# A change to a kernel

A Trainium2 kernel in raw Bass. Each change is traced through the code before it is run; then its result is given, and at the end why.

## The inputs

The reference program's inputs, by name, type and shape:

~~~text
x: float32 [1, 2048, 256]
ctx_2048: float32 [1, 1601, 512]
mask_S_fk1: float32 [2048]
mask_S_fk0: float32 [2048]
L0_xattn_Wq: float32 [256, 1024]
L0_xattn_Wk: float32 [512, 1024]
L0_xattn_Wv: float32 [512, 1024]
L0_xattn_Wo: float32 [1024, 256]
L0_xattn_bo: float32 [256]
L0_xattn_token_indices_A: int32 [2]
L0_xattn_token_indices_B: int32 [2]
L1_xattn_wq: float32 [256, 256]
L1_xattn_wk: float32 [512, 64]
L1_xattn_wv: float32 [512, 64]
L1_xattn_wo: float32 [256, 256]
L1_xattn_norm_w: float32 [256]
L2_xattn_Wq: float32 [256, 1024]
L2_xattn_Wk: float32 [512, 1024]
L2_xattn_Wv: float32 [512, 1024]
L2_xattn_Wo: float32 [1024, 256]
L2_xattn_bo: float32 [256]
L2_xattn_token_indices_A: int32 [2]
L2_xattn_token_indices_B: int32 [2]
L3_xattn_Wq: float32 [256, 1024]
L3_xattn_Wk: float32 [512, 1024]
L3_xattn_Wv: float32 [512, 1024]
L3_xattn_Wo: float32 [1024, 256]
L3_xattn_bo: float32 [256]
L3_xattn_token_indices_A: int32 [2]
L3_xattn_token_indices_B: int32 [2]
~~~

## The kernel

This version passes the check below. Parts that the changes do not touch are left out, as marked.

~~~python
from contextlib import ExitStack
import numpy as np
import concourse.bass as bass
from concourse import mybir
from concourse.alu_op_type import AluOpType as ALU
F32 = mybir.dt.float32
F32R = mybir.dt.float32r
I32 = mybir.dt.int32
ACT = mybir.ActivationFunctionType
AX = mybir.AxisListType
P128 = 128
BIG, HEADS, D = 3, 16, 64
GROUPS, D1 = 4, 16
ROUNDS = HEADS // GROUPS
NQ, NK, C, CC = 2048, 1601, 256, 512
PAIRS = HEADS // 2
QT, KT = NQ // P128, -(-NK // P128)
KREST = NK - (KT - 1) * P128
KP = NK + 1
KCH = [(0, 402), (402, 400), (802, 400), (1202, 400)]
JQ = NQ // 512
CT, CCT = C // P128, CC // P128
SUNITS = QT * len(KCH)
# ... lines 24 to 28 left out
MROW = 3 * QD + D1
NP = 7
HU = KT * JQ
# ... lines 32 to 38 stand in the diff
GSTEPS = range(0, KT - 2)
def rows_of(t):
    return KREST if t == KT - 1 else P128
def words(ap):
    return ap.bitcast(F32)
def part(n, j, parts=4):
    return range(n * j // parts, n * (j + 1) // parts)
# ... lines 46 to 52 left out
def s_tiles(h, g, u):
    if g >= ROW_STEP:
        v = u + (JQ * len(PV[ROW_STEP + 1]) if g > ROW_STEP else 0)
        return 2, (part(SUNITS, v, HU) if h + 2 < HEADS else range(0))
    v = JQ * sum(len(PV[i + 1]) for i in range(g)) + u
    if h + 1 >= HEADS:
# ... lines 59 to 66 stand in the diff
    return None
def takes_row(h, g, u):
    return g == ROW_STEP and u == 0 and h + 1 < HEADS
# ... lines 70 to 77 left out
def g_s_units(t):
# ... lines 79 to 81 left out
    return list(range(a * SUNITS // len(GSTEPS), (a + 1) * SUNITS // len(GSTEPS)))
def ring_order():
    out = []
    for l in range(BIG):
# ... lines 86 to 92 stand in the diff
                    if takes_row(h, g, u):
                        out.append(("m", first + h + 1, 0))
                    if o_item(h, g, u) is not None:
                        out.append(("o", l * PAIRS + (h - 3) // 2, o_item(h, g, u)))
                    ahead, tiles = s_tiles(h, g, u)
                    out += [("s", first + h + ahead, i) for i in tiles]
                if takes_sums(h, g):
                    out += [("z", first + h - 1, c) for c in range(2)]
        out += [("z", first + HEADS - 1, c) for c in range(2)]
# ... lines 102 to 105 left out
DVE_AT = {}
for _k in RING:
    if _k[0] != "z":
        DVE_AT[_k] = len(DVE_AT) + 1
# ... lines 110 to 112 left out
    for qd in range(QUADS):
# ... lines 114 to 118 left out
def attention_layers(nc, a):
    with ExitStack() as ctx:
        base = 16512
        def at(name, shape, offset, dt=F32):
            return nc.alloc_sbuf_tensor_at(name, shape, dt, offset=offset)
        def sem(name):
            return ctx.enter_context(nc.semaphore(name))
# ... lines 126 to 142 left out
        xacc = at("xacc", [128, CT, NQ], o)
# ... lines 144 to 147 left out
        QS = [at(f"QS{b}", [128, NQ], o + 8192 * b, F32R) for b in range(3)]
# ... lines 149 to 151 left out
        KS = [at(f"KS{b}", [128, KP], o + 6432 * b, F32R) for b in range(3)]
        o += 3 * 6432
        gwq = at("gwq", [128, CT, 128], o - 6432)
        gwo = at("gwo", [128, C], o - 6432 + 1024)
        KX = [at(f"KX{b}", [128, KP], o + 6432 * b, F32R) for b in range(2)]
        o += 2 * 6432
# ... lines 158 to 163 stand in the diff
        x_out = at("x_out", [128, QT, C], o)
        rawQ = at("rawQ", [128, NQ], o + 32768)
        o += 8192 * NP
        acc = [at(f"acc{b}", [128, JQ, 512], o + 8192 * b) for b in range(2)]
        wqh = at("wqh", [128, PAIRS, CT, 128], o, F32R)
# ... lines 169 to 177 stand in the diff
        Zs = at("Zs", [128, 2, 512], o + 4096)
        R = at("R", [128, 2, 512], o + 8192)
        o += 12288
        wo = [at(f"wo{b}", [128, C], o + 1024 * b) for b in range(2)]
        o += 2048
        o = main
        ch = at("ch", [128, CCT, KP], o, F32R)
# ... lines 185 to 200 stand in the diff
        bias_l = at("bias_l", [2, NQ], o + 16384, F32R)
        o += 26624
        wk_raw = [at(f"wk_raw{b}", [128, CCT, 128], o + 2048 * b) for b in range(2)]
# ... lines 204 to 218 stand in the diff
        GR = R[:, 0, :]
        dK = dram("k_parts", (BIG * PAIRS, 2, 2, D, KP))
        dKG = dram("gk_parts", (2, 128, KP))
        dV = dram("v_tiles", (BIG * PAIRS, 128, KT, 128))
        dWq = dram("wq_parts", (BIG, 2, 128, PAIRS, CT, 128))
        dQ = dram("q_parts", (BIG * PAIRS, 2, 128, NQ))
        dExt = dram("key_rows", (BIG, NROWS, KP))
        dBias = dram("bias_rows", (2, 2, NQ))
        def bank(name):
            return ctx.enter_context(nc.psum_tensor(name, [128, 512], F32))
        ST = [bank(f"ST{i}") for i in range(3)]
# ... lines 230 to 244 left out
        d_sv, d_bias, d_ext = sem("d_sv"), sem("d_bias"), sem("d_ext")
# ... lines 246 to 248 left out
        act_wv, dve_wv = sem("act_wv"), sem("dve_wv")
        act_wq, dve_wq = sem("act_wq"), sem("dve_wq")
        pe_k, act_k, dve_k = sem("pe_k"), sem("act_k"), sem("dve_k")
# ... lines 252 to 258 stand in the diff
        d_v = [sem(f"d_v{b}") for b in range(2)]
        d_q = [sem(f"d_q{i}") for i in range(NSTG)]
        act_xh, dve_xl = sem("act_xh"), sem("dve_xl")
        pe_q, act_qh, act_qw, pool_ql = sem("pe_q"), sem("act_qh"), sem("act_qw"), sem("pool_ql")
        pe_s, pe_m, pe_o, pe_z = sem("pe_s"), sem("pe_m"), sem("pe_o"), sem("pe_z")
        dve_ss, act_z = sem("dve_ss"), sem("act_z")
        dve_m = sem("dve_m")
        pe_st, act_p, pe_pv = sem("pe_st"), sem("act_p"), sem("pe_pv")
# ... lines 267 to 273 left out
        gpe_q, gact_q, gdve_q = sem("gpe_q"), sem("gact_q"), sem("gdve_q")
        gpe_o, gdve_x = sem("gpe_o"), sem("gdve_x")
        gd_q = sem("gd_q")
# ... lines 277 to 279 left out
        gpe_st, gact_p, gpe_pv = sem("gpe_st"), sem("gact_p"), sem("gpe_pv")
# ... lines 281 to 283 left out
        def wait(eng, s, value):
            if value > 0:
                eng.wait_ge(s, value)
# ... lines 287 to 302 left out
        def wait_ring(eng, at):
# ... lines 304 to 308 left out
            else:
                eng.wait_ge(dve_ss, DVE_AT[kind, n, i])
        def wait_added(eng, H, t):
            if t == 0:
                t = 1
            wait(eng, dve_a, added_by(dve_tiles, H, t))
            wait(eng, pool_a, added_by(pool_tiles, H, t))
        def added_by(tiles, H, t):
            mine = tiles(H % HEADS)
            return adds_before(tiles, H) + 2 * (mine.index(t) + 1) if t in mine else 0
# ... lines 319 to 325 stand in the diff
            for i in range(2):
                h = QT // 2 * 128
                sp.dma_start(x_land[i][:, :, :], a["x"][i * h:(i + 1) * h, :].rearrange("(t p) c -> p t c", p=128))\
# ... lines 329 to 334 left out
            for l in range(BIG):
                sp.dma_start(tok_i[:, l, :], a["tok"][l, :, :]).then_inc(d_tok, 16)
                sp.dma_start(bo[:, l, :], a["bo"][l, :, :]).then_inc(d_small, 16)
            sp.dma_start(nw[:, :], a["nw"][:, :]).then_inc(d_small, 16)
            def load_wk(m):
                src = (a["gwk"], a["gwv"])[m] if m < 2 else a["wk"][m - 2, :, :, :]
# ... lines 341 to 346 stand in the diff
                load_wk(m)
            for u in range(2):
                load_wv(u)
# ... lines 350 to 352 left out
            sp.dma_start(dBias[:, 0, :], words(bias_h[:, :])).then_inc(d_bias, 16)
            sp.dma_start(dBias[:, 1, :], words(bias_l[:, :])).then_inc(d_bias, 16)
# ... lines 355 to 365 left out
            def store_k(m):
                b, parts = m % 2, (skh, skl)
                for r in range(2):
# ... lines 369 to 372 left out
                    if m == 0:
                        sp.dma_start(dKG[r, :, :], words(parts[r][b][:, :])).then_inc(d_k[b], 16)
# ... lines 375 to 385 left out
            for qd in range(QUADS):
                if qd < BIG:
                    sp.wait_ge(dve_ext, qd + 1)
                    sp.dma_start(dExt[qd, 0:4, :], words(ext[1:NROWS, :])).then_inc(d_ext, 16)
                    sp.dma_start(dExt[qd, 4:5, :], words(ext[0:1, :])).then_inc(d_ext, 16)
                sp.wait_ge(act_v, KT * (qd + 1))
                for w in range(4):
                    sp.dma_start(dV[4 * qd + w, :, :, :], sv[:, w, :, :]).then_inc(d_sv, 16)
                for i in range(4):
                    store_k(2 + 4 * qd + i)
                    next_wk(2 + 4 * qd + i)
                    u, n = 4 * qd + 4 + i, 4 * qd + i
                    if u + 2 < BIG * PAIRS:
                        sp.wait_ge(dve_wv, u + 1)
                        load_wv(u + 2)
                    sp.wait_ge(dve_wq, n + 1)
                    sp.dma_start(dWq[n // PAIRS, 0, :, n % PAIRS, :, :], words(wqs_h[n % 2][:, :, :])).then_inc(d_wqo[n % 2], 16)
# ... lines 403 to 408 stand in the diff
            sp.wait_ge(d_ext, 32 * BIG)
# ... lines 410 to 428 stand in the diff
            def load_head_qx(H):
                e = H % 2 * D
                for r in range(2):
                    sp.dma_start(words(QX[H % 2][r * D:r * D + D, :]), dQ[H // 2, r, e:e + D, :]).then_inc(d_x[H % 2], 16)
            def load_v(n):
                sp.dma_start(Vp[n % 2][:, :, :], dV[n, :, :, :]).then_inc(d_v[n % 2], 16)
            def load_wo(n):
                sp.dma_start(wo[n % 2][:, :], a["wo"][n, :, :]).then_inc(d_wo[n % 2], 16)
            def max_row(H):
# ... lines 438 to 466 stand in the diff
                            load_head_q(H)
                            load_head_qx(H)
# ... lines 469 to 492 stand in the diff
                for i, r in enumerate(order):
                    rows = QD if i < 3 else D1
                    src = (hi, lo)[r]
                    sp.dma_start(words(to[i * QD:i * QD + rows, :]), src[0:rows, :]).then_inc(done, 16)
            def group_q(h):
# ... lines 498 to 500 left out
                elif h >= 2:
                    sp.wait_ge(gpe_st, (h - 1) * GUNITS)
                q = slice(g * QD, g * QD + QD)
                stack(GQ[h % 2], words(Q4hi[q, :]), words(Q4lo[q, :]), (0, 1, 0, 1), gd_q)
            def group_max(h):
                sp.wait_ge(gdve_mrow, h + 1)
                sp.dma_start(words(GQ[h % 2][MROW:MROW + 1, :]).rearrange("o (t p) -> o t p", p=128),
                             words(mrow[:, :])).then_inc(gd_m, 16)
            def group_layer():
                sp.wait_ge(pe_st, HU * HEADS)
# ... lines 511 to 513 left out
                for g in range(GROUPS):
                    k = slice(g * QD, g * QD + QD)
                    stack(KG[g], dKG[0, k, :], dKG[1, k, :], (0, 0, 1, 1), gd_k)
                for h in range(HEADS):
                    group_q(h)
                    if h % GROUPS == 0 and h + GROUPS < HEADS:
                        sp.dma_start(gwq[:, :, :], a["gwq"][h // GROUPS + 1, :, :, :]).then_inc(gd_wq, 16)
                    group_max(h)
# ... lines 522 to 528 stand in the diff
                    head(l, h)
                if l == 0:
                    group_layer()
            for t in range(0, QT, 4):
# ... lines 533 to 535 left out
            sp.wait_ge(d_out, 16 * QT // 4)
        @block.gpsimd
        def _(gp):
            gp.memset(ident[:, :], 0.0).then_inc(pool_set, 1)
            gp.wait_ge(pool_set, 1)
            gp.affine_select(out=ident[:, :], in_=ident[:, :], compare_op=ALU.not_equal, fill=1.0, base=0,
                             pattern=[[-1, 128]], channel_multiplier=1).then_inc(pool_set, 1)
            gp.memset(ones[:, :], 1.0).then_inc(pool_set, 1)
            gp.iota(row_no[:, 0:1], [[0, 1]], base=0, channel_multiplier=1).then_inc(pool_set, 1)
            gp.wait_ge(pool_set, 4)
            gp.wait_ge(d_bias, 32)
            gp.memset(sv[64:128, :, KT - 1, :], 0.0).then_inc(pool_sv, 1)
            gp.wait_ge(pool_sv, 1)
            gp.wait_ge(act_g, 4)
            gp.memset(Vg[:, :, :].rearrange("p t (g d) -> p (t g) d", g=GROUPS)[:, :, D1:QD], 1.0).then_inc(pool_vg, 1)
            def divide(H, j):
                c, r, e = j // 2, slice(64 * (j % 2), 64 * (j % 2) + 64), H % 2
                gp.wait_ge(dve_r, 2 * H + c + 1)
                gp.wait_ge(act_o, 2 * H + c + 1)
                wait(gp, pe_o, 8 * (H // 2))
                wait(gp, pool_on, 4 * H + j)
                gp.tensor_tensor(On[64 * e:64 * e + 64, j * 512:(j + 1) * 512], Oraw[r, c, :], R[r, c, :], ALU.mult)\
                    .then_inc(pool_on, 1)
            def head(H):
                first = adds_before(pool_tiles, H)
                for t in range(3, KT):
                    k = rows_of(t)
                    if H % HEADS > 0 and t in (7, 8, 9, 10):
                        if H % HEADS + 1 < HEADS:
                            gp.wait_ge(pool_a, first + 2 * (t - 3))
                        divide(H - 1, t - 7)
                        gp.wait_ge(pool_on, 4 * H - 3 + t - 7)
                    if t not in pool_tiles(H % HEADS):
                        continue
                    for c in range(2):
                        q = slice(2 * c, 2 * c + 2)
                        out = acc[H % 2][0:k, q, :]
                        gp.wait_ge(act_p, HU * H + JQ * t + 2 * c + 2)
                        if t == 3:
                            gp.wait_ge(dve_a, added_by(dve_tiles, H, 2) - 1 + c)
                        else:
                            gp.wait_ge(pool_a, first + 2 * (t - 4) + c + 1)
                        gp.tensor_tensor(out, out, P[0:k, slot(H, t), q, :], ALU.add).then_inc(pool_a, 1)
            def group_divide(h):
                g = h % GROUPS
                gp.wait_ge(gdve_r, h + 1)
                if g == 0 and h > 0:
                    gp.wait_ge(gpe_o, 8 * (h // GROUPS))
                for j in range(JQ):
                    q = slice(j * QD, j * QD + QD)
                    gp.tensor_tensor(On[g * QD:g * QD + QD, j * 512:(j + 1) * 512], Oraw[q, h % 2, :], GR[q, :],
                                     ALU.mult).then_inc(gpool_on, 1)
            def group_layer():
                gp.wait_ge(pe_st, HU * HEADS)
                gp.wait_ge(pool_on, 4 * HEADS)
                for k in KG:
                    gp.memset(words(k[3 * QD:4 * QD, :]), 1.0).then_inc(pool_ones, 1)
                for h in range(HEADS):
# ... lines 594 to 601 stand in the diff
                for j in range(JQ):
                    divide(l * HEADS + HEADS - 1, j)
# ... lines 604 to 606 left out
        def _(pe):
# ... lines 608 to 647 left out
            for qd in range(QUADS):
                pe.wait_ge(dve_wv, 4 * qd + 4)
# ... lines 650 to 660 left out
            def s_tile(H, i):
                at = RING_AT["s", H, i]
                if i == 0:
                    pe.wait_ge(d_s[H % 3], 64 * (H // 3 + 1))
# ... lines 665 to 668 left out
            def transpose_max(H):
                at = RING_AT["m", H, 0]
                pe.wait_ge(dve_m, H + 1)
                wait_ring(pe, at)
                pe.transpose(SS[at % 3][0:QT, 0:128], negm[:, :], ident[:, :]).then_inc(pe_m, 1)
            def scores(H, t, j):
                n, k = HU * H + JQ * t + j, rows_of(t)
# ... lines 676 to 681 stand in the diff
                pe.matmul(bank, KS[H % 3][0:MXROW + 1, t * 128:t * 128 + k], QS[H % 3][0:MXROW + 1, q],
                          start=False, stop=True).then_inc(pe_st, 1)
            def values(H, t):
                k, e, n = rows_of(t), H % 2, H // 2
                if t == 0:
                    pe.wait_ge(d_v[n % 2], 16 * (n // 2 + 1))
                    wait(pe, act_o, 2 * H)
# ... lines 689 to 692 left out
                last.then_inc(pe_pv, 1)
            def sums(H):
                wait_added(pe, H, KT - 1)
                for c in range(2):
# ... lines 697 to 701 left out
                    last.then_inc(pe_z, 1)
            def output(n, i):
# ... lines 704 to 709 left out
                pe.matmul(SS[at % 3][:, :], wo[n % 2][:, ct * 128:(ct + 1) * 128], On[:, j * 512:(j + 1) * 512],
                          start=True, stop=True).then_inc(pe_o, 1)
            def q_phase(l):
                H0 = l * HEADS
                wait(pe, act_p, HU * H0)
                pe.wait_ge(d_wq, 32 * (l + 1))
                for q in range(QITEMS):
                    n, p, j = QITEMS * l + q, q // JQ, slice(q % JQ * 512, q % JQ * 512 + 512)
                    if p == 0:
                        pe.wait_ge(dve_xl, JQ * l + q + 1)
                    if q >= 3:
                        pe.wait_ge(act_qw, n - 2)
                    bank = ST[q % 3][:, :]
                    for ct in range(CT):
                        pe.matmul(bank, wqh[:, p, ct, :], xh[:, ct, j], start=ct == 0, stop=False)
                        pe.matmul(bank, wqh[:, p, ct, :], xl[:, ct, j], start=False, stop=False)
                        last = pe.matmul(bank, wql[:, p, ct, :], xh[:, ct, j], start=False, stop=ct == CT - 1)
# ... lines 727 to 734 stand in the diff
            def head(l, h):
                H = l * HEADS + h
                for g in range(STEPS):
                    for u, (on, t, j) in enumerate(units(h, g)):
# ... lines 739 to 746 left out
                    pe.wait_ge(act_p, HU * H + JQ * (PV[g][-1] + 1))
# ... lines 748 to 751 left out
            def end(l):
# ... lines 753 to 755 left out
            def group_project(rnd):
                pe.wait_ge(gd_wq, 16 * (rnd + 1))
                for j in range(JQ):
# ... lines 759 to 761 left out
                    last.then_inc(gpe_q, 1)
            def group_s(h, i):
                if i == 0:
                    pe.wait_ge(gd_q, 64 * (h + 1))
                    wait(pe, gdve_mrow, h)
                if i >= len(GS):
                    pe.wait_ge(gdve_s, h * SUNITS + i - len(GS) + 1)
                else:
                    wait(pe, gdve_s, h * SUNITS)
# ... lines 771 to 773 left out
                pe.matmul(GS[i % len(GS)][:, 0:w], GQ[h % 2][0:MROW, qt * 128:(qt + 1) * 128],
                          KG[h % GROUPS][0:MROW, o:o + w], start=True, stop=True).then_inc(gpe_s, 1)
            def group_transpose_max(h):
                pe.wait_ge(gdve_m, h + 1)
                pe.transpose(SS[0][0:QT, 0:128], negm[:, :], ident[:, :]).then_inc(gpe_m, 1)
            def group_sums(h):
                pe.wait_ge(gact_o, h + 1)
                wait(pe, gact_z, h)
                pe.matmul(GZB[:, :], sel[:, :], Oraw[:, h % 2, :], start=True, stop=True).then_inc(gpe_z, 1)
            def group_attend(h, bank_free=lambda j: None):
                g, other = h % GROUPS, h + 1 < HEADS
                def scores(t, j):
                    k = rows_of(t)
                    if t > 0:
                        pe.wait_ge(gact_p, h * GUNITS + JQ * (t - 1) + j + 1)
                    pe.matmul(GST[j][0:k, :], KG[g][0:MROW + 1, t * 128:t * 128 + k],
                              GQ[h % 2][0:MROW + 1, j * 512:(j + 1) * 512], start=True, stop=True).then_inc(gpe_st, 1)
# ... lines 791 to 816 left out
            def group_output(rnd):
                pe.wait_ge(gd_wo, 16 * (rnd + 1))
                for i in range(CT * JQ):
                    ct, j = i % CT, i // CT
                    if ct == 0:
                        pe.wait_ge(gpool_on, 4 * GROUPS * rnd + 4 * (GROUPS - 1) + j + 1)
                    if i >= 4:
                        pe.wait_ge(gdve_x, 8 * rnd + i - 3)
                    pe.matmul(GST[i % 4][:, :], gwo[:, ct * 128:(ct + 1) * 128], On[:, j * 512:(j + 1) * 512],
                              start=True, stop=True).then_inc(gpe_o, 1)
                pe.wait_ge(gdve_x, 8 * rnd + 8)
            def all_p(h):
                pe.wait_ge(gact_p, (h + 1) * GUNITS)
            def group_layer():
                pe.wait_ge(dve_ss, DVE_AT["o", PAIRS - 1, 7])
# ... lines 832 to 845 left out
                for h in range(HEADS):
                    if h % GROUPS == 3 and h + 1 < HEADS:
                        all_p(h - 1)
                        rnd = h // GROUPS + 1
                        group_project(rnd)
                        group_attend(h, lambda j: pe.wait_ge(gdve_q, 4 * rnd + j + 1))
# ... lines 852 to 865 left out
            pe.wait_ge(dve_ss, DVE_AT["o", BIG * PAIRS - 1, 7])
            for t in range(QT):
                if t >= 3:
                    pe.wait_ge(dve_out, t - 2)
                for ct in range(CT):
                    last = pe.transpose(ST[t % 3][:, ct * 128:(ct + 1) * 128], xacc[:, ct, t * 128:(t + 1) * 128],
                                        ident[:, :])
                last.then_inc(pe_out, 1)
        @block.scalar
# ... lines 875 to 880 stand in the diff
                     PB[BEFORE_AT["x", i, 0] % 8][:, :].rearrange("p (t c q) -> p c t q", t=2, c=2)).then_inc(act_set, 1)
            for t in range(KT):
                bank, k = PB[BEFORE_AT["c", t, 0] % 8][:, :].rearrange("p (c k) -> p c k", c=CCT), rows_of(t)
                act.wait_ge(pe_set, QT // 2 + t + 1)
                copy(ch[:, :, t * 128:t * 128 + k], bank[:, :, 0:k]).then_inc(act_set, 1)
            copy(ch[:, :, NK:KP], bank[:, :, KREST - 1:KREST]).then_inc(act_set, 1)
            def split_wk(m):
                act.wait_ge(d_wk[m % 2], 16 * (m // 2 + 1))
                wait(act, pe_k, 4 * (m - 1))
                copy(wkh[m % 2][:, :, :], wk_raw[m % 2][:, :, :]).then_inc(act_wk, 1)
            def split_wv(u):
                act.wait_ge(d_wv[u % 2], 16 * (u // 2 + 1))
                wait(act, pe_v, KT * (u // 4))
                copy(wvh[:, :, u % 4, :], wv_raw[u % 2][:, :, :]).then_inc(act_wv, 1)
            def split_wq(n):
                act.wait_ge(d_wqr[n % 2], 16 * (n // 2 + 1))
                wait(act, d_wqo[n % 2], 32 * (n // 2))
                copy(wqs_h[n % 2][:, :, :], wq_raw[n % 2][:, :, :]).then_inc(act_wq, 1)
            def take_k(m):
                for c, (o, w) in enumerate(KCH):
                    act.wait_ge(pe_k, 4 * m + c + 1)
                    bank = PB[BEFORE_AT["k", m, c] % 8]
                    if m == 1:
                        copy(vt[:, o:o + w], bank[:, 0:w]).then_inc(act_k, 1)
                    else:
                        if c == 0 and m >= 2:
                            wait(act, d_k[m % 2], k_stored(m - 2))
                        copy(skh[m % 2][:, o:o + w], bank[:, 0:w]).then_inc(act_k, 1)
# ... lines 909 to 923 left out
            for qd in range(QUADS):
                wait(act, d_sv, 64 * qd)
                for t in range(KT):
                    k = rows_of(t)
                    act.wait_ge(pe_v, KT * qd + t + 1)
                    copy(sv[0:k, :, t, :], PB[BEFORE_AT["v", qd, t] % 8][0:k, :].rearrange("k (w d) -> k w d", w=4))\
                        .then_inc(act_v, 1)
                for i in range(4):
                    m, u, n = 2 + 4 * qd + i, 4 * qd + 4 + i, 4 * qd + i
                    take_k(m)
                    if m + 2 < NW:
                        split_wk(m + 2)
# ... lines 936 to 942 stand in the diff
                    act.wait_ge(pe_pv, at - NP + 1)
# ... lines 944 to 949 stand in the diff
                    act.activation(P[0:k, slot(H, t), j, :], ST[n % 3][0:k, :], ACT.Exp, scale=SCALE).then_inc(act_p, 1)
            def take_o(H):
                act.wait_ge(pe_pv, KT * (H + 1))
                for c in range(2):
                    if H % HEADS > 0:
                        act.wait_ge(pool_on, 4 * H - 2 + 2 * c)
                    copy(Oraw[:, c, :], OAB[c][:, :]).then_inc(act_o, 1)
            def take_z(H):
                for c in range(2):
                    act.wait_ge(pe_z, 2 * H + c + 1)
# ... lines 960 to 981 stand in the diff
                H = l * HEADS + h
                for g in range(STEPS):
                    if takes_sums(h, g - 1):
                        take_z(H - 1)
                    for on, t, j in units(h, g):
# ... lines 987 to 994 stand in the diff
                    act.wait_ge(gpe_q, 4 * rnd + j + 1)
                    if rnd > 0 and j == 0:
                        act.wait_ge(gd_q, GROUPS * 64 * rnd)
                    copy(Q4hi[:, j * 512:(j + 1) * 512], GST[j][:, :]).then_inc(gact_q, 1)
            def group_take_z(h):
                act.wait_ge(gpe_z, h + 1)
                wait(act, gdve_r, h)
                copy(Z, GZB[:, :]).then_inc(gact_z, 1)
            def group_attend(h):
                for t in range(KT):
                    k = rows_of(t)
                    for j in range(JQ):
                        u = JQ * t + j
                        act.wait_ge(gpe_st, h * GUNITS + u + 1)
# ... lines 1009 to 1017 left out
                copy(Oraw[:, h % 2, :], GOB[:, :]).then_inc(gact_o, 1)
                group_take_z(h)
            def group_layer():
                act.wait_ge(dve_ss, DVE_AT["o", PAIRS - 1, 7])
# ... lines 1022 to 1043 left out
        def _(dve):
# ... lines 1045 to 1052 left out
            for t in range(KT):
                bank, k = PB[BEFORE_AT["c", t, 0] % 8][:, :].rearrange("p (c k) -> p c k", c=CCT), rows_of(t)
                dve.wait_ge(act_set, QT // 2 + t + 1 + (t == KT - 1))
                q = slice(t * 128, t * 128 + k)
                dve.tensor_tensor(cl[:, :, q], bank[:, :, 0:k], ch[:, :, q], ALU.subtract).then_inc(dve_cl, 1)
# ... lines 1058 to 1077 left out
            def key_rows(l):
                if l == 0:
                    dve.wait_ge(pool_set, 4)
                    dve.wait_ge(d_tok, 16 * BIG)
# ... lines 1082 to 1104 left out
                wait(dve, d_ext, 32 * l)
# ... lines 1106 to 1108 left out
            for u in range(2):
                split_wv(u)
            take_k(0)
# ... lines 1112 to 1117 stand in the diff
                for i in range(4):
                    m, u, n = 2 + 4 * qd + i, 4 * qd + 4 + i, 4 * qd + i
                    take_k(m)
                    if m + 2 < NW:
                        split_wk(m + 2)
# ... lines 1123 to 1128 stand in the diff
                dve.tensor_reduce(mpart[H % 2][:, i // len(KCH), c:c + 1], SS[RING_AT["s", H, i] % 3][:, 0:w],
                                  AX.X, ALU.max).then_inc(dve_ss, 1)
            def head_max(H):
                dve.wait_ge(dve_ss, DVE_AT["s", H, SUNITS - 1])
                wait(dve, pe_m, H)
                dve.tensor_reduce(negm[:, :], mpart[H % 2][:, :, :], AX.X, ALU.max, negate=True).then_inc(dve_m, 1)
            def max_row(H):
                dve.wait_ge(pe_m, H + 1)
                wait(dve, d_m, 16 * H)
                dve.tensor_copy(mrow[:, :], SS[RING_AT["m", H, 0] % 3][0:QT, 0:128]).then_inc(dve_ss, 1)
            def add(H, t):
                k = rows_of(t)
                for c in range(2):
                    q = slice(2 * c, 2 * c + 2)
                    out = acc[H % 2][0:k, q, :]
                    dve.wait_ge(act_p, HU * H + JQ * t + 2 * c + 2)
                    if t == 1:
                        wait(dve, pe_z, 2 * (H - 1))
# ... lines 1147 to 1150 left out
            def reciprocals(H, c):
                dve.wait_ge(act_z, 2 * H + c + 1)
                wait(dve, pool_on, 4 * H)
                dve.reciprocal(R[:, c, :], Zs[:, c, :]).then_inc(dve_r, 1)
            def add_output(n, i):
                dve.wait_ge(pe_o, 8 * n + i + 1)
                x, bank = xacc[:, i % CT, i // CT * 512:i // CT * 512 + 512], SS[RING_AT["o", n, i] % 3]
                if n % PAIRS == 0:
                    dve.wait_ge(d_small, 16 * (BIG + 1))
                    dve.scalar_tensor_tensor(x, bank[:, :], bo[:, n // PAIRS, i % CT:i % CT + 1], x, ALU.add, ALU.add)\
                        .then_inc(dve_ss, 1)
                else:
# ... lines 1163 to 1177 stand in the diff
                    for u in range(len(units(h, g))):
                        if takes_row(h, g, u):
                            max_row(H + 1)
                        if o_item(h, g, u) is not None:
                            add_output(l * PAIRS + (h - 3) // 2, o_item(h, g, u))
# ... lines 1183 to 1196 left out
            def end(l):
                H, n = l * HEADS + HEADS - 1, l * PAIRS + PAIRS - 1
                for c in range(2):
# ... lines 1200 to 1205 stand in the diff
                    dve.wait_ge(gact_q, 4 * rnd + j + 1)
                    dve.tensor_tensor(Q4lo[:, q], GST[j][:, :], Q4hi[:, q], ALU.subtract).then_inc(gdve_q, 1)
            def group_s_max(h, i):
                w = KCH[i % len(KCH)][1]
                if i == 0:
                    wait(dve, gdve_m, h)
                dve.wait_ge(gpe_s, h * SUNITS + i + 1)
                dve.tensor_reduce(mpart[0][:, i // len(KCH), i % len(KCH):i % len(KCH) + 1], GS[i % len(GS)][:, 0:w],
                                  AX.X, ALU.max).then_inc(gdve_s, 1)
            def group_max(h):
                dve.wait_ge(gdve_s, (h + 1) * SUNITS)
                dve.tensor_reduce(negm[:, :], mpart[0][:, :, :], AX.X, ALU.max, negate=True).then_inc(gdve_m, 1)
                dve.wait_ge(gpe_m, h + 1)
                wait(dve, gd_m, 16 * h)
                dve.tensor_copy(mrow[:, :], SS[0][0:QT, 0:128]).then_inc(gdve_mrow, 1)
            def group_reciprocals(h):
                dve.wait_ge(gact_z, h + 1)
                wait(dve, gpool_on, 4 * h)
# ... lines 1224 to 1231 left out
            def group_add(rnd):
                for i in range(CT * JQ):
                    ct, j = i % CT, i // CT
# ... lines 1235 to 1240 stand in the diff
                                      None, ALU.mult).then_inc(dve_sel, 1)
                for j in range(JQ):
                    dve.wait_ge(pe_sq, j + 1)
                    dve.tensor_scalar(rawQ[:, j * 512:(j + 1) * 512], GB[j][:, :], 1.0 / C, EPS, ALU.mult, ALU.add)\
                        .then_inc(dve_var, 1)
                for j in range(JQ):
                    q = slice(j * 512, (j + 1) * 512)
# ... lines 1248 to 1273 left out
            for t in range(QT):
                dve.wait_ge(pe_out, t + 1)
                dve.tensor_copy(x_out[:, t, :], ST[t % 3][:, 0:C]).then_inc(dve_out, 1)
# ... lines 1277 to 1331 left out
~~~

## The check

Each version is built for the chip and then run in the instruction-level simulator with its race detector on. The run must end, and the outputs must be finite and agree with the reference within bounds. A version can fail by a data race, a semaphore race, a deadlock, NaN or inf, wrong values, a read of memory that it has not written, or a refusal by the build. The simulator fills memory that was never written with NaN and refuses most reads of bytes that still belong to an earlier tile.

## Change 1, to the kernel above

~~~diff
--- before.py
+++ after.py
@@ -32,7 +32,9 @@
 QITEMS = PAIRS * JQ
 SROWS = D + 4
 MXROW = SROWS
-NSTG = 5
+NSTG = 11
+S_FROM, S_TO = 10, 26
+ROW_ITEM = S_TO + 1
 QUADS = BIG * PAIRS // 4
 NW = BIG * PAIRS + 2
 GUNITS = KT * JQ
@@ -59,8 +61,7 @@
         return 1, range(0)
     return 1, (part(SUNITS, v, BEFORE_ROW) if h == 0 else part(SUNITS, HU - BEFORE_ROW + v, HU))
 def q_tiles(q):
-    first = 10
-    return part(SUNITS, q - first, QITEMS - first) if q >= first else range(0)
+    return part(SUNITS, q - S_FROM, S_TO - S_FROM) if S_FROM <= q < S_TO else range(0)
 def o_item(h, g, u):
     if h % 2 == 1 and h >= 3 and g < 2 and u % 2 == 0:
         return 4 * g + u // 2
@@ -86,7 +87,8 @@
         first = l * HEADS
         for q in range(QITEMS):
             out += [("s", first, i) for i in q_tiles(q)]
-        out.append(("m", first, 0))
+            if q == ROW_ITEM:
+                out.append(("m", first, 0))
         for h in range(HEADS):
             for g in range(STEPS):
                 for u in range(len(units(h, g))):
@@ -158,6 +160,7 @@
         Vp = [at(f"Vp{b}", [128, KT, 128], o + 6656 * b) for b in range(2)]
         o += 2 * 6656
         P = at("P", [128, NP, JQ, 512], o)
+        staging = [o + 32768 + 4096 * i for i in range(NSTG - 5)]
         xh = at("xh", [128, CT, NQ], o, F32R)
         xl = at("xl", [128, CT, NQ], o + 16384, F32R)
         PG = [at(f"PG{i}", [128, 512], o + 2048 * i) for i in range(16)]
@@ -169,9 +172,11 @@
         wql = at("wql", [128, PAIRS, CT, 128], o + 8192, F32R)
         xq = at("xq", [128, CT, NQ], o)
         o += 16384
-        sth = [at(f"sth{i}", [128, 512], o + 4096 * i, F32R) for i in range(NSTG)]
-        stl = [at(f"stl{i}", [128, 512], o + 4096 * i + 2048, F32R) for i in range(NSTG)]
-        stw = [at(f"stw{i}", [128, 512], o + 4096 * i + 2048) for i in range(NSTG)]
+        staging = [o + 4096 * i for i in range(5)] + staging
+        sth = [at(f"sth{i}", [128, 512], b, F32R) for i, b in enumerate(staging)]
+        stl = [at(f"stl{i}", [128, 512], b + 2048, F32R) for i, b in enumerate(staging)]
+        stw = [at(f"stw{i}", [128, 512], b + 2048) for i, b in enumerate(staging)]
+        stq = [at(f"stq{i}", [128, 2, 512], b) for i, b in enumerate(staging)]
         On = at("On", [128, NQ], o)
         o += 8192
         Oraw = at("Oraw", [128, 2, 512], o)
@@ -185,16 +190,24 @@
         o += 25632
         cl = at("cl", [128, CCT, KP], o, F32R)
         o += 25632
+        skh = [at(f"skh{b}", [128, KP], o + 12864 * b, F32R) for b in range(2)]
+        skl = [at(f"skl{b}", [128, KP], o + 12864 * b + 6432, F32R) for b in range(2)]
+        o += 2 * 12864
+        wq_raw = [at(f"wq_raw{b}", [128, CT, 128], o + 1024 * b) for b in range(2)]
+        wqs_h = [at(f"wqs_h{b}", [128, CT, 128], o + 2048 + 1024 * b, F32R) for b in range(2)]
+        wqs_l = [at(f"wqs_l{b}", [128, CT, 128], o + 4096 + 1024 * b, F32R) for b in range(2)]
+        o += 6144
+        x_land = [at(f"x_land{i}", [128, QT // 2, C], o + 8192 * i) for i in range(2)]
+        vt = at("vt", [128, KP], o)
+        o += 16384
         c_land = at("c_land", [128, KT, CC], o)
         key, hit, hit2 = (at(n, [NROWS, KP], o + 6432 * i) for i, n in enumerate(("key", "hit", "hit2")))
         ext = at("ext", [NROWS, KP], o + 3 * 6432, F32R)
         o += 26624
-        x_land = [at(f"x_land{i}", [128, QT // 2, C], o + 8192 * i) for i in range(2)]
-        vt = at("vt", [128, KP], o)
-        o += 16384
-        skh = [at(f"skh{b}", [128, KP], o + 12864 * b, F32R) for b in range(2)]
-        skl = [at(f"skl{b}", [128, KP], o + 12864 * b + 6432, F32R) for b in range(2)]
-        o += 2 * 12864
+        wv_raw = [at(f"wv_raw{b}", [128, CCT, 128], o + 2048 * b) for b in range(2)]
+        wvh = at("wvh", [128, CCT, 4, 128], o + 4096, F32R)
+        wvl = at("wvl", [128, CCT, 4, 128], o + 4096 + 8192, F32R)
+        o += 4096 + 16384
         sv = at("sv", [128, 4, KT, 128], o)
         msk = at("msk", [2, NQ], o)
         bias_h = at("bias_h", [2, NQ], o + 8192, F32R)
@@ -204,15 +217,7 @@
         wkh = [at(f"wkh{b}", [128, CCT, 128], o + 4096 + 2048 * b, F32R) for b in range(2)]
         wkl = [at(f"wkl{b}", [128, CCT, 128], o + 8192 + 2048 * b, F32R) for b in range(2)]
         o += 12288
-        wv_raw = [at(f"wv_raw{b}", [128, CCT, 128], o + 2048 * b) for b in range(2)]
-        wvh = at("wvh", [128, CCT, 4, 128], o + 4096, F32R)
-        wvl = at("wvl", [128, CCT, 4, 128], o + 4096 + 8192, F32R)
-        o += 4096 + 16384
-        wq_raw = [at(f"wq_raw{b}", [128, CT, 128], o + 1024 * b) for b in range(2)]
-        wqs_h = [at(f"wqs_h{b}", [128, CT, 128], o + 2048 + 1024 * b, F32R) for b in range(2)]
-        wqs_l = [at(f"wqs_l{b}", [128, CT, 128], o + 4096 + 1024 * b, F32R) for b in range(2)]
-        o += 6144
-        KG = [KX[0], KX[1], KS[0], KS[1]]
+        KG = [KS[1], KX[0], KS[0], KX[1]]
         GQ = [QX[0], QX[1]]
         Q4hi, Q4lo = QS[0], QS[1]
         Z = Zs[:, 0, :]
@@ -252,7 +257,6 @@
         pe_g, act_g = sem("pe_g"), sem("act_g")
         pe_v, act_v = sem("pe_v"), sem("act_v")
         dve_bias, dve_tok, dve_ext = sem("dve_bias"), sem("dve_tok"), sem("dve_ext")
-        sp_go = sem("sp_go")
         d_wq, d_wo, d_m = sem("d_wq"), [sem(f"d_wo{b}") for b in range(2)], sem("d_m")
         d_s = [sem(f"d_s{b}") for b in range(3)]
         d_x = [sem(f"d_x{b}") for b in range(2)]
@@ -319,7 +323,9 @@
         def k_stored(m):
             return 32 + 64 * (m // 2) if m % 2 == 0 else 64 * (m // 2)
         def slot(H, t):
-            return (KT * H + t) % NP
+            return (KT * (H % HEADS) + t) % NP
+        def q_stored(l, q):
+            return 16 * (l * len(range(q % NSTG, QITEMS, NSTG)) + q // NSTG + 1)
         block = ctx.enter_context(nc.Block())
         @block.sync
         def _(sp):
@@ -341,6 +347,8 @@
                 sp.dma_start(wk_raw[m % 2][:, :, :], src[:, :, :]).then_inc(d_wk[m % 2], 16)
             def load_wv(u):
                 sp.dma_start(wv_raw[u % 2][:, :, :], a["wv"][u, :, :, :]).then_inc(d_wv[u % 2], 16)
+            def load_wq(l, r):
+                sp.dma_start(words((wqh, wql)[r][:, :, :, :]), dWq[l, r, :, :, :, :]).then_inc(d_wq, 16)
             def load_wq_raw(n):
                 sp.dma_start(wq_raw[n % 2][:, :, :], a["wq"][n, :, :, :]).then_inc(d_wqr[n % 2], 16)
             for m in range(2):
@@ -403,6 +411,10 @@
                     sp.dma_start(dWq[n // PAIRS, 1, :, n % PAIRS, :, :], words(wqs_l[n % 2][:, :, :])).then_inc(d_wqo[n % 2], 16)
                     if n + 2 < BIG * PAIRS:
                         load_wq_raw(n + 2)
+                    if n == BIG * PAIRS - 2:
+                        sp.wait_ge(d_sv, 64 * QUADS)
+                        load_wq(0, 0)
+                        load_wq(0, 1)
             sp.wait_ge(d_k[0], k_stored(NW - 2))
             sp.wait_ge(d_k[1], k_stored(NW - 1))
             sp.wait_ge(d_sv, 64 * QUADS)
@@ -410,19 +422,18 @@
             sp.wait_ge(act_g, 4)
             for b in range(2):
                 sp.wait_ge(d_wqo[b], 32 * (BIG * PAIRS // 2))
-            sp.sem_inc(sp_go, 1)
             def load_head_k(H):
                 b, n = H % 3, H // 2
                 sp.dma_start(words(KS[b][0:D, :]), dK[n, H % 2, 0, :, :]).then_inc(d_s[b], 16)
                 sp.dma_start(words(KS[b][D:D + NROWS, :]), dExt[H // HEADS, :, :]).then_inc(d_s[b], 16)
-                sp.dma_start(words(QS[b][D:SROWS, :]), dBias.rearrange("m r q -> (m r) q")).then_inc(d_s[b], 16)
+            def load_head_b(H):
+                sp.dma_start(words(QS[H % 3][D:SROWS, :]), dBias.rearrange("m r q -> (m r) q")).then_inc(d_s[H % 3], 16)
             def load_head_kx(H):
                 sp.dma_start(words(KX[H % 2][:, :]), dK[H // 2, H % 2, :, :, :].rearrange("r d k -> (r d) k"))\
                     .then_inc(d_x[H % 2], 16)
             def wait_q(H):
-                for i in range(JQ):
-                    n = JQ * (H // 2) + i
-                    sp.wait_ge(d_q[n % NSTG], 32 * (n // NSTG + 1))
+                for q in range(JQ * (H // 2 % PAIRS), JQ * (H // 2 % PAIRS) + JQ):
+                    sp.wait_ge(d_q[q % NSTG], q_stored(H // HEADS, q))
             def load_head_q(H):
                 e = H % 2 * D
                 sp.dma_start(words(QS[H % 3][0:D, :]), dQ[H // 2, 1, e:e + D, :]).then_inc(d_s[H % 3], 16)
@@ -438,29 +449,25 @@
                 sp.wait_ge(dve_ss, DVE_AT["m", H, 0])
                 sp.dma_start(words(QS[H % 3][MXROW:MXROW + 1, :]).rearrange("o (t p) -> o t p", p=128),
                              words(mrow[:, :])).then_inc(d_m, 16)
+            def first_loads():
+                for H in range(3):
+                    load_head_k(H)
+                    load_head_b(H)
+                for H in range(2):
+                    load_head_kx(H)
+                for n in range(2):
+                    load_v(n)
+                    load_wo(n)
             def q_phase(l):
                 H0, n0 = l * HEADS, l * PAIRS
-                wait(sp, pe_z, 2 * H0)
-                for r, to in ((0, wqh), (1, wql)):
-                    sp.dma_start(words(to[:, :, :, :]), dWq[l, r, :, :, :, :]).then_inc(d_wq, 16)
-                wait(sp, pe_st, HU * H0)
-                for H in range(H0, H0 + 3):
-                    load_head_k(H)
-                for H in range(H0, H0 + 2):
-                    load_head_kx(H)
-                wait(sp, pe_pv, KT * H0)
-                for n in range(n0, n0 + 2):
-                    load_v(n)
-                wait(sp, pe_o, 8 * n0)
-                for n in range(n0, n0 + 2):
-                    load_wo(n)
+                if l == 2:
+                    sp.wait_ge(pe_z, 2 * H0)
+                    load_wq(l, 1)
                 for q in range(QITEMS):
                     n = QITEMS * l + q
-                    p, j, i = n0 + q // JQ, slice(q % JQ * 512, q % JQ * 512 + 512), n % NSTG
-                    sp.wait_ge(act_qh, n + 1)
-                    sp.dma_start(dQ[p, 1, :, j], words(sth[i][:, :])).then_inc(d_q[i], 16)
                     sp.wait_ge(pool_ql, n + 1)
-                    sp.dma_start(dQ[p, 0, :, j], words(stl[i][:, :])).then_inc(d_q[i], 16)
+                    sp.dma_start(dQ[n0 + q // JQ, :, :, q % JQ * 512:q % JQ * 512 + 512].rearrange("r d q -> d r q"),
+                                 stq[q % NSTG][:, ::-1, :]).then_inc(d_q[q % NSTG], 16)
                     if q == 6:
                         wait_q(H0)
                         for H in range(H0, H0 + 2):
@@ -469,24 +476,34 @@
                     if q == 12:
                         wait_q(H0 + 2)
                         load_head_q(H0 + 2)
-                max_row(H0)
+                    if q == ROW_ITEM:
+                        max_row(H0)
+                if l == 2:
+                    sp.wait_ge(pe_o, 8 * n0)
+                    load_wo(n0 + 1)
             def head(l, h):
-                H = l * HEADS + h
+                H, end = l * HEADS + h, (BIG if l > 0 else 1) * HEADS
                 if h + 1 < HEADS:
                     max_row(H + 1)
+                elif H + 1 < end:
+                    sp.wait_ge(pe_z, 2 * H)
+                    load_wq(l + 1, 0)
                 sp.wait_ge(pe_st, HU * (H + 1))
+                if H + 3 < end:
+                    load_head_k(H + 3)
+                    load_head_b(H + 3)
                 if h + 3 < HEADS:
-                    load_head_k(H + 3)
                     wait_q(H + 3)
                     load_head_q(H + 3)
+                if H + 2 < end:
+                    load_head_kx(H + 2)
                 if h + 2 < HEADS:
-                    load_head_kx(H + 2)
                     wait_q(H + 2)
                     load_head_qx(H + 2)
-                if h % 2 == 1 and h + 4 < HEADS:
+                if h % 2 == 1 and H + 4 < end:
                     sp.wait_ge(pe_pv, KT * (H + 1))
                     load_v(H // 2 + 2)
-                if h % 2 == 1 and h >= 3 and h + 2 < HEADS:
+                if h % 2 == 1 and h >= 3 and H + 2 < end:
                     sp.wait_ge(pe_o, 8 * (H // 2))
                     load_wo(H // 2 + 1)
             def stack(to, hi, lo, order, done):
@@ -522,7 +539,27 @@
                     if h % GROUPS == 1 and h > GROUPS:
                         sp.wait_ge(gpe_o, 8 * (h // GROUPS))
                         sp.dma_start(gwo[:, :], a["gwo"][h // GROUPS, :, :]).then_inc(gd_wo, 16)
-                sp.wait_ge(gdve_x, 8 * ROUNDS)
+                    if h == HEADS - 3:
+                        sp.wait_ge(gpe_q, 4 * ROUNDS)
+                        for r in range(2):
+                            load_wq(1, r)
+                        for n in range(PAIRS, PAIRS + 2):
+                            load_v(n)
+                            load_wo(n)
+                    if h == HEADS - 2:
+                        load_head_k(HEADS)
+                    if h == HEADS - 1:
+                        load_head_kx(HEADS)
+                sp.wait_ge(gpe_st, (HEADS - 1) * GUNITS)
+                load_head_k(HEADS + 2)
+                sp.wait_ge(gpe_st, HEADS * GUNITS)
+                sp.wait_ge(gd_q, 64 * HEADS)
+                for H in range(HEADS, HEADS + 3):
+                    load_head_b(H)
+                load_head_kx(HEADS + 1)
+                sp.wait_ge(gpe_o, 8 * ROUNDS)
+                load_head_k(HEADS + 1)
+            first_loads()
             for l in range(BIG):
                 q_phase(l)
                 for h in range(HEADS):
@@ -594,8 +631,9 @@
                     group_divide(h)
             for l in range(BIG):
                 for n in range(QITEMS * l, QITEMS * (l + 1)):
+                    i = n % QITEMS % NSTG
                     gp.wait_ge(act_qw, n + 1)
-                    gp.tensor_tensor(stl[n % NSTG][:, :], stw[n % NSTG][:, :], sth[n % NSTG][:, :], ALU.subtract)\
+                    gp.tensor_tensor(stl[i][:, :], stw[i][:, :], sth[i][:, :], ALU.subtract)\
                         .then_inc(pool_ql, 1)
                 for h in range(HEADS):
                     head(l * HEADS + h)
@@ -676,6 +714,9 @@
                 if t == 0 and j == 0:
                     pe.wait_ge(d_x[H % 2], 48 * (H // 2 + 1))
                     pe.wait_ge(d_m, 16 * (H + 1))
+                u = n % (HU * HEADS)
+                if u < 3:
+                    pe.wait_ge(act_qw, QITEMS * (H // HEADS) + max(i for i in range(QITEMS) if i % 3 == n % 3) + 1)
                 wait(pe, act_p, n - 2)
                 bank, q = ST[n % 3][0:k, :], slice(j * 512, (j + 1) * 512)
                 pe.matmul(bank, KX[H % 2][:, t * 128:t * 128 + k], QX[H % 2][:, q], start=True, stop=False)
@@ -727,8 +768,8 @@
                     last.then_inc(pe_q, 1)
                     for i in q_tiles(q):
                         s_tile(H0, i)
-                transpose_max(H0)
-                pe.wait_ge(act_qw, QITEMS * (l + 1))
+                    if q == ROW_ITEM:
+                        transpose_max(H0)
                 for t in PV[0]:
                     for j in range(JQ):
                         scores(H0, t, j)
@@ -875,6 +916,14 @@
         def _(act):
             def copy(out, in_):
                 return act.activation(out, in_, ACT.Copy)
+            def wait_stored(l, slots):
+                for i in slots:
+                    act.wait_ge(d_q[i], q_stored(l, max(range(i, QITEMS, NSTG))))
+            def split_x(l, j):
+                if l == 0 and j == 0:
+                    act.wait_ge(d_ext, 32 * BIG)
+                q = slice(j * 512, j * 512 + 512)
+                copy(xh[:, :, q], xacc[:, :, q]).then_inc(act_xh, 1)
             for i in range(QT // 2):
                 act.wait_ge(pe_set, i + 1)
                 copy(xacc[:, :, 2 * i * 128:(2 * i + 2) * 128].rearrange("p c (t q) -> p c t q", t=2),
@@ -936,7 +985,8 @@
                     if u < BIG * PAIRS:
                         split_wv(u)
                     split_wq(n)
-            act.wait_ge(sp_go, 1)
+                    if qd == QUADS - 1:
+                        split_x(0, i)
             def exps(H, t):
                 at = KT * H + t
                 if at % (KT * HEADS) >= NP:
@@ -944,6 +994,8 @@
                     wait_added(act, (at - NP) // KT, (at - NP) % KT)
                 else:
                     act.wait_ge(pe_q, QITEMS * (H // HEADS + 1))
+                    if t >= 4:
+                        wait_stored(H // HEADS, range(5 + 2 * (t - 4), 7 + 2 * (t - 4)))
                 for j in range(JQ):
                     n, k = HU * H + JQ * t + j, rows_of(t)
                     act.wait_ge(pe_st, n + 1)
@@ -960,22 +1012,24 @@
                     copy(Zs[:, c, :], SS[RING_AT["z", H, c] % 3][:, :]).then_inc(act_z, 1)
             def q_phase(l):
                 H0 = l * HEADS
-                wait(act, pe_pv, KT * H0)
                 if l > 0:
+                    act.wait_ge(pe_pv, KT * H0)
                     wait_added(act, H0 - 1, KT - 1)
-                for j in range(JQ):
-                    if l == 1:
-                        act.wait_ge(gdve_x, 8 * (ROUNDS - 1) + 2 * j + 2)
-                    elif l > 1:
-                        act.wait_ge(dve_ss, DVE_AT["o", l * PAIRS - 1, 2 * j + 1])
-                    q = slice(j * 512, j * 512 + 512)
-                    copy(xh[:, :, q], xacc[:, :, q]).then_inc(act_xh, 1)
+                    for j in range(JQ):
+                        if l == 1:
+                            act.wait_ge(gdve_x, 8 * (ROUNDS - 1) + 2 * j + 2)
+                        else:
+                            act.wait_ge(dve_ss, DVE_AT["o", l * PAIRS - 1, 2 * j + 1])
+                        split_x(l, j)
+                else:
+                    act.wait_ge(d_sv, 64 * QUADS)
                 for q in range(QITEMS):
-                    n = QITEMS * l + q
+                    n, i = QITEMS * l + q, q % NSTG
                     act.wait_ge(pe_q, n + 1)
-                    wait(act, d_q[n % NSTG], 32 * (n // NSTG))
-                    copy(sth[n % NSTG][:, :], ST[q % 3][:, :]).then_inc(act_qh, 1)
-                    copy(stw[n % NSTG][:, :], ST[q % 3][:, :]).then_inc(act_qw, 1)
+                    if q >= NSTG:
+                        act.wait_ge(d_q[i], q_stored(l, q - NSTG))
+                    copy(sth[i][:, :], ST[q % 3][:, :]).then_inc(act_qh, 1)
+                    copy(stw[i][:, :], ST[q % 3][:, :]).then_inc(act_qw, 1)
                 for t in PV[0]:
                     exps(H0, t)
             def head(l, h):
@@ -987,8 +1041,7 @@
                         if j == 0:
                             exps(H + on, t)
                 if h == 0:
-                    for i in range(NSTG):
-                        act.wait_ge(d_q[i], 32 * len(range(i, QITEMS * (l + 1), NSTG)))
+                    wait_stored(l, range(5))
                 take_o(H)
             def group_hi(rnd):
                 for j in range(JQ):
@@ -1112,6 +1165,10 @@
             for m in range(2):
                 split_wk(m + 2)
                 split_wv(m + 2)
+            def split_x(l, j):
+                q = slice(j * 512, j * 512 + 512)
+                dve.wait_ge(act_xh, JQ * l + j + 1)
+                dve.tensor_tensor(xl[:, :, q], xacc[:, :, q], xh[:, :, q], ALU.subtract).then_inc(dve_xl, 1)
             for qd in range(QUADS):
                 if qd < BIG:
                     key_rows(qd)
@@ -1123,6 +1180,8 @@
                     if u < BIG * PAIRS:
                         split_wv(u)
                     split_wq(n)
+                    if qd == QUADS - 1:
+                        split_x(0, i)
             def s_max(H, i):
                 dve.wait_ge(pe_s, SUNITS * H + i + 1)
                 w, c = KCH[i % len(KCH)][1], i % len(KCH)
@@ -1163,15 +1222,14 @@
                     dve.tensor_tensor(x, bank[:, :], x, ALU.add).then_inc(dve_ss, 1)
             def q_phase(l):
                 H0 = l * HEADS
-                for j in range(JQ):
-                    q = slice(j * 512, j * 512 + 512)
-                    dve.wait_ge(act_xh, JQ * l + j + 1)
-                    dve.tensor_tensor(xl[:, :, q], xacc[:, :, q], xh[:, :, q], ALU.subtract).then_inc(dve_xl, 1)
+                if l > 0:
+                    split_x(l, JQ - 1)
                 for q in range(QITEMS):
                     for i in q_tiles(q):
                         s_max(H0, i)
-                head_max(H0)
-                max_row(H0)
+                    if q == ROW_ITEM:
+                        head_max(H0)
+                        max_row(H0)
             def head(l, h):
                 H = l * HEADS + h
                 for g in range(STEPS):
@@ -1200,6 +1258,8 @@
                     reciprocals(H, c)
                 for i in range(8):
                     add_output(n, i)
+                    if l == 1 and i % 2 == 1 and i > 1:
+                        split_x(l + 1, (i - 3) // 2)
             def group_lo(rnd):
                 for j in range(JQ):
                     q = slice(j * 512, (j + 1) * 512)
@@ -1235,6 +1295,8 @@
                     dve.wait_ge(gpe_o, 8 * rnd + i + 1)
                     x = xacc[:, ct, j * 512:(j + 1) * 512]
                     dve.tensor_tensor(x, GST[i % 4][:, :], x, ALU.add).then_inc(gdve_x, 1)
+                    if rnd == ROUNDS - 1 and i % 2 == 1 and i > 1:
+                        split_x(1, (i - 3) // 2)
             def group_layer():
                 for j in range(GROUPS):
                     dve.tensor_scalar(sel[:, j * QD:(j + 1) * QD], ones[:, 0:QD], ident[:, j * QD + D1:j * QD + D1 + 1],
~~~

### Trace

**1. Hunks in order.**
- `NSTG` 5→11; `S_FROM, S_TO, ROW_ITEM` = 10, 26, 27.
- `q_tiles` now spans q 10..25; ring entry "m" moves to q 27.
- Six staging slots sit in `P` at +32768; `stq` is a [128,2,512] view of a slot.
- The preparation buffers are reordered; `KG` is permuted.
- `sp_go` is removed; `slot` restarts per layer; `q_stored` is added.
- SP: early `load_wq`, `load_head_b`, `first_loads`, one store per q item, next-layer prefetches in `head` and `group_layer`.
- Pool: index `n % QITEMS % NSTG`.
- PE: `act_qw` wait for the first three scores of a layer; transpose at q 27.
- ACT: `wait_stored`, `split_x`.
- DVE: `split_x` in the last quad, in `group_add` and in `end`.

**2. s tiles.** `part(64, q-10, 16)` gives 4 tiles for each of q 10..25: 0..3 first, 60..63 last, all 64. PE, DVE and `ring_order` share `q_tiles` and `ROW_ITEM`, so the three orders agree. PE at q=10 needs `d_s` at its full 64: K 16, rows 16, bias 16, Q 16. SP issues the Q part at q=6, after `wait_q(H0)` on items 0..3, which are already issued. No cycle.

**3. Counts on `d_q`.** Slots 0..9 hold 3 items per layer and slot 10 holds 2. `q_stored(0,0)`=16, `q_stored(0,22)`=48, `q_stored(1,0)`=64, `q_stored(1,10)`=16*(2+0+1)=48. Each item now adds 16 once. Can two stores be in flight on one semaphore, which the Trainium skill's DMA page warns about? ACT waits `q_stored(l, q-NSTG)` before it refills a slot, and the next store follows through `act_qw` and `pool_ql`. Across layers, `wait_stored(l, range(5))` covers 0..4 and t=4,5,6 cover 5,6 / 7,8 / 9,10. All eleven are drained.

**4. The merged store.** `sth` is half 0 of `stq` and `stl` is half 1. `stq[...][:, ::-1, :]` sends stl to `dQ[p,0]` and sth to `dQ[p,1]`, as the two old stores did. Dropping `act_qh` leaves `pool_ql`; Pool waited for `act_qw`, which ACT posts after the sth copy, and Pool reads sth itself. Dim 0 is still the partition and the reversed step stays inside the row. Whether the slicer accepts a negative step is builder behaviour that the lines do not show; this remains a risk.

**5. P slots.** Slot 4 starts at 4*8192=32768. Extra staging 5,6 fills slot 4; 7,8 slot 5; 9,10 slot 6, ending at 57344. `exps` waits for exactly those pairs. xh and xl fill slots 0..3, released by `pe_q` at 32*(l+1). Without the per-layer restart, layer 1 would begin at slot 208%7=5; with it, the tests `at % 208 >= 7` and `at - NP` agree. The previous layer's P readers are covered by `pe_pv` and `wait_added` in ACT's `q_phase`.

**6. Layout overlap.** `main` and the QX line are left out. If `main` precedes QS and QX takes 16384, P starts at +86432, xh/xl end at 119200, extra staging ends at 143776, wqh/wql run to 160160 and On staging to 180640. Preparation: skh/skl to 76992, wq to 83136, x_land/vt to 99520, c_land/ext to 126144, wv to 146624, sv to 173248, wk to 185536.
- xh/xl against ext (118816..): closed by `act.wait_ge(d_ext, 32 * BIG)`, and DVE follows `act_xh`. vt was consumed before the quads, as far as `act_g` shows; the PE lines are omitted.
- wqh/wql against wvl and sv: SP has passed `act_v` for quad 5, hence all `pe_v`, then waits `d_sv` 384.
- Staging 0..4 against sv and wk: ACT waits `d_sv` 384 and has taken all `pe_k`.

The read of `dWq[0]` at n=22 follows writes 0..7: `split_wq(20)` and `(21)` already waited for `d_wqo`.

**7. PSUM after `sp_go` is gone.** PE q=0 waits only `d_wq` 32 and `dve_xl` 1, while `take_k(25)` may still run. Does ST[0] belong to K item 25? `d_wq` is issued after `store_k(24)`, so m=24 is drained. Order length by visible counts: 8 + 13 + 8, 4 for "g" (from `act_g` 4), then 6*29, total 207; m=25 takes indices 203..206, banks 3..6 mod 8. With ST as the first three of `PB`, none is ST. The `PB` list and the order's body are left out, so this rests on that reading. SS is first used at q=10, after `dve_xl` 4, which follows `take_k(25)` on both readers. No race is shown.

**8. First scores of a layer.** u=0, layer 1: n=832, 832%3=1, the last q on ST[1] is 31, wait 64. u=1: bank 2, q=29, wait 62. u=2: bank 0, q=30, wait 63. Each bank's last q reader is covered.

**9. Prefetch layer 1→2.** h=13 loads K(32) into KS[2], the buffer of 29, after `pe_st`; h=14 K(33), KX(32); h=15 K(34), KX(33), V(17). `load_wq(2, 0)` covers acc[0] and waits `pe_z` 62, sums through head 30; head 31 uses acc[1]. wql waits `pe_z` 64. wo(16) waits `pe_o` 120, wo(17) 128. Each entry is loaded once.

**10. Prefetch in the group layer.** `KG` 12..15 = KS1, KX0, KS0, KX1. K(16) goes to KS1 at h=14 after 13*GUNITS; KX(16) to KX0 at h=15 after 14*GUNITS. K(18) goes to KS0 after 15*GUNITS. KX(17) waits for all 16. K(17) goes to KS2, shared with gwq and gwo, after `gpe_o` 32. Bias rows follow `gd_q` 1024, so Q4hi and Q4lo are read out. The wq load at h=13 follows `gpe_q` 16, the last projection. Semaphore totals: `d_s[1]` for head 16 reaches 384=64*6.

**11. `split_x` cycles.** In `group_add`, i=3 waits `act_xh` 5; ACT needs `gdve_x` 26, and DVE has posted 28. i=5 and 7 behave alike; j=3 comes in `q_phase`. In `end(1)`, i=3 needs "o" item 1, already done. In the quads both engines reach `split_x(0, i)` after the same items. No deadlock; the PG reads precede `gpe_o`.

**12. Weighing.** No fault follows from the printed lines. The riskiest new accesses are PE's early ST writes in layer 0, closed by `d_wq` behind `store_k(24)` plus the bank arithmetic of step 7, and the extra staging under P, closed by `wait_stored`. Remaining doubt: the reversed slice and the unseen bank order. The forecast is a pass.

Verdict before the run: it passes the check (chance of passing: 71 in 100).

### Result

The version read memory that it had not written, or went out of bounds.

~~~text
RuntimeError: Attempt to read data for sbuf tensor stq0_138 (id: 95) accessed memory that's potentially conflicting with
  - sth0_105 (line 125, 
~~~

## Trying a fix

The message refuses a read through `stq0_138` (id 95) because its bytes conflict with `sth0_105`, to which "line 125" belongs; it is cut there. `at` allocates `sth`, `stl`, `stw` and `stq` as four separate tensors per slot. For slot 0, ACT writes `sth[0]` and `stw[0]`, and Pool writes `stl[0]`; nothing writes `stq[0]`. After `pool_ql`, the merged store reads `stq[q % NSTG][:, ::-1, :]`, bytes that belong to the other handles. The added `stq` allocation and that store set this off, in all eleven slots. Waits cannot cure it: producers and store need one tensor. Slicing the halves from `stq` does this at the allocation, leaves every user unchanged and keeps the single store. `F32R` outputs need a bitcast; `stw` stays F32.

~~~diff
--- before.py
+++ after.py
@@ -174,8 +174,8 @@
         o += 16384
         staging = [o + 4096 * i for i in range(5)] + staging
-        sth = [at(f"sth{i}", [128, 512], b, F32R) for i, b in enumerate(staging)]
-        stl = [at(f"stl{i}", [128, 512], b + 2048, F32R) for i, b in enumerate(staging)]
-        stw = [at(f"stw{i}", [128, 512], b + 2048) for i, b in enumerate(staging)]
         stq = [at(f"stq{i}", [128, 2, 512], b) for i, b in enumerate(staging)]
+        sth = [s[:, 0, :].bitcast(F32R) for s in stq]
+        stl = [s[:, 1, :].bitcast(F32R) for s in stq]
+        stw = [s[:, 1, :] for s in stq]
         On = at("On", [128, NQ], o)
         o += 8192
~~~

Writes and the store now share `stq`, at the same addresses and with the same dtypes, so the store reads bytes its own tensor owns. Slicing a bitcast view already occurs in `stack`, and slicing an indexed view in `GR`. The bitcast from F32 to `F32R` is the less familiar direction. Slots 5 to 10 still alias `P`, which is written in other slots before they drain; a byte-wise check allows that. Unseen bank order could still hide a second fault. A pass is likelier. Chance of passing: 77 in 100.

The patched version passed the check.

The run confirms that taking both halves from `stq` ends the refusal, and that no second fault shows under the check; the patched version was not run on a chip. Addresses, dtypes and waits stay as they were, so the patch quiets the name check while the program does the same. It adds no order and gives up nothing. The try's "producers and store need one tensor" holds only for the merged store: two stores from the separate `sth` and `stl` would each read the tensor that was written, as before the change. That was not tried; it gives up the merged store, and each item would then add 32 to `d_q`, so `q_stored` would have to count by 32. The message is cut and names only `stq0` and `sth0`; that `stl` and the other ten slots would be refused too is read from the code.

## Why change 1 failed

The check states the deciding rule: the simulator refuses most reads of bytes that still belong to an earlier tile, here `sth0`. Before the change, the two stores read `sth[i]` and `stl[i]` under the names that ACT and Pool had written.

By the code a chip should read the same bytes under either name, since the Trainium skill's DMA page describes a descriptor by addresses and a byte count, with no tensor name; how a chip's DMA handles the reversed step is not shown.
On a chip. Not run on a chip.

The trace in hindsight. Step 1 went wrong first: it called `stq` a "[128,2,512] view of a slot". Step 4 built on that with "`sth` is half 0 of `stq` and `stl` is half 1". It checked addresses, halves and the semaphore order, and assumed that a read under another name was acceptable.

The added line `stq = [at(f"stq{i}", [128, 2, 512], b) ...]` shows otherwise: it makes a new allocation, and its only use is the store's source. A search for a writer named `stq` finds none. `stw` shows the pattern that survives: ACT writes it, Pool reads it under that name, and only then is `stl` written over it.

Step 4 placed its doubt on whether the slicer takes a negative step; the patched version keeps `[:, ::-1, :]` and passes, so the step was not the fault. Step 12 repeated the error with "No fault follows from the printed lines": it doubts the reversed slice of `stq`, but not the reading of bytes written under other names.

To carry over. When a change reads a buffer through a newly allocated tensor at the same address, look for the instruction that writes those bytes under the new name; a bitcast or slice of the written tensor keeps the name, a second allocation does not.
